# A change to a kernel

A Trainium2 kernel in raw Bass. Each change is traced through the code before it is run; then its result is given, and at the end why.

## The inputs

From the reference program:

~~~python
kernel_name = 'mk_dlrm_tower_d1_rec_r8_2fca9b'
~~~

The reference program's inputs, by name, type and shape:

~~~text
dense_ctx: float32 [512, 16]
ids: int32 [512, 32]
tbl_0: float32 [12500, 256]
tbl_1: float32 [1000, 256]
tbl_2: float32 [1000, 256]
tbl_3: float32 [1250, 256]
tbl_4: float32 [12500, 256]
tbl_5: float32 [12500, 256]
tbl_6: float32 [12500, 256]
tbl_7: float32 [1000, 256]
tbl_8: float32 [12500, 256]
tbl_9: float32 [1000, 256]
tbl_10: float32 [1250, 256]
tbl_11: float32 [1250, 256]
tbl_12: float32 [1000, 256]
tbl_13: float32 [1250, 256]
tbl_14: float32 [1000, 256]
tbl_15: float32 [1000, 256]
tbl_16: float32 [12500, 256]
tbl_17: float32 [1250, 256]
tbl_18: float32 [12500, 256]
tbl_19: float32 [1250, 256]
tbl_20: float32 [12500, 256]
tbl_21: float32 [1250, 256]
tbl_22: float32 [1250, 256]
tbl_23: float32 [1000, 256]
tbl_24: float32 [1000, 256]
tbl_25: float32 [1250, 256]
tbl_26: float32 [1250, 256]
tbl_27: float32 [1250, 256]
tbl_28: float32 [1250, 256]
tbl_29: float32 [1250, 256]
tbl_30: float32 [1000, 256]
tbl_31: float32 [1000, 256]
W_top1: float32 [512, 512]
b_top1: float32 [512]
W_top2: float32 [512, 256]
b_top2: float32 [256]
W_top3: float32 [256, 1]
~~~

## The kernel

This version passes the check below.

~~~python
from contextlib import ExitStack
import concourse.bass as bass
from concourse import mybir
F32 = mybir.dt.float32
I32 = mybir.dt.int32
U8 = mybir.dt.uint8
ALU = mybir.AluOpType
ACT = mybir.ActivationFunctionType
P = 128
FIELDS = 32
QUADS = P // FIELDS
BATCH = 512
DIM = 256
CHUNKS = DIM // P
GROUPS = BATCH // QUADS
SLOTS = FIELDS // QUADS
H1 = 512
H2 = 256
N1 = H1 // P
N2 = H2 // P
DENSE = 16
ROW_BYTES = DIM * 4
LOOKED_UP = FIELDS - 1
HOT_CHUNKS = 8
BLOCK = 128
BLOCKS = BATCH // BLOCK
BLOCK_GROUPS = BLOCK // QUADS
BLOCK_FETCHES = BLOCK_GROUPS - 1
FETCHES = BLOCKS * BLOCK_FETCHES
OWN = QUADS * LOOKED_UP
PAIRS = FETCHES // 2
RING = 24
OCTET = 8
SINGLE = (43, 84, 119)
SP_ROWS = 352
ACT_ROWS = P * len(SINGLE) - SP_ROWS
ACT_ROW_PAIRS = range(20, 36)
LOAD = 32
GATHERED = tuple(n for n in range(FETCHES) if n not in SINGLE)
IDLE_PASSES = 17
def group_of(fetch):
    return fetch + fetch // BLOCK_FETCHES
def groups_by(pair):
    fetches = 2 * pair + 2
    return fetches + fetches // BLOCK_FETCHES
def dots_by_pair():
    at = {}
    for octet in range(GROUPS // OCTET - 1):
        first = next(pair for pair in range(PAIRS + 2) if groups_by(pair - 2) >= OCTET * (octet + 1))
        for n, part in enumerate(((0, 3), (3, 6), (6, 8))):
            at.setdefault(first + n, []).append((octet, part))
    return at
DOTS_AT = dots_by_pair()
BLOCK_READY = {b: 1 + max(pair for pair, work in DOTS_AT.items()
                          for octet, _ in work if octet == (b + 1) * BLOCK_GROUPS // OCTET - 1)
               for b in range(BLOCKS - 1)}
def tower_kernel(nc, ids, single_ids, hot_ids, hot_table, tables, dense, w1, w2, vectors, y):
    hot_rows = hot_table.shape[0] // HOT_CHUNKS
    with ExitStack() as ctx:
        def sb(name, shape, dt=F32):
            return ctx.enter_context(nc.sbuf_tensor(name, shape, dt))
        def psum(name, shape):
            return ctx.enter_context(nc.psum_tensor(name, shape, F32))
        def sem(name):
            return ctx.enter_context(nc.semaphore(name))
        ids_sb = sb("ids_sb", [P, 2, FETCHES], I32)
        idx = sb("idx", [P, FETCHES], I32)
        ident = sb("ident", [P, P])
        rows = sb("rows", [P, RING, DIM])
        single_sb = sb("single_sb", [1, 2, SP_ROWS + ACT_ROWS], I32)
        row_at = sb("row_at", [1, SP_ROWS + ACT_ROWS], I32)
        single_rows = sb("single_rows", [P, len(SINGLE), DIM])
        hot_ids_sb = sb("hot_ids_sb", [P, BATCH], I32)
        hot_number_i = sb("hot_number_i", [P, HOT_CHUNKS], I32)
        hot_number = sb("hot_number", [P, HOT_CHUNKS])
        hot_sb = sb("hot_sb", [P, HOT_CHUNKS, DIM])
        mask = sb("mask", [P, HOT_CHUNKS, BATCH])
        hot_xt = sb("hot_xt", [P, CHUNKS, BATCH])
        xt = sb("xt", [P, 2, 2, CHUNKS, QUADS, FIELDS])
        last_xt = sb("last_xt", [P, 2, CHUNKS, QUADS, FIELDS])
        z = sb("z", [P, SLOTS, BATCH])
        w1_sb = sb("w1_sb", [P, SLOTS, H1])
        w2_sb = sb("w2_sb", [P, N1, H2])
        vec_sb = sb("vec_sb", [P, N1 + 2 * N2])
        h1 = sb("h1", [P, N1, BLOCK])
        h2 = sb("h2", [P, N2, BLOCK])
        y_row = sb("y_row", [1, BATCH])
        single_u8 = single_rows[:].bitcast(U8)
        tables_u8 = tables.rearrange("r d -> (r d)").bitcast(U8)
        b1 = vec_sb[:, 0:N1]
        b2 = vec_sb[:, N1:N1 + N2]
        w3 = vec_sb[:, N1 + N2:N1 + 2 * N2]
        xt_ps = psum("xt_ps", [P, 2, 2, CHUNKS, P])
        gram_ps = psum("gram_ps", [P, 2, OCTET, P])
        act_ps = psum("act_ps", [P, 4, BLOCK])
        dve_ps = psum("dve_ps", [P, 4, BLOCK])
        h1_ps = [act_ps[:, 0, :], dve_ps[:, 0, :], act_ps[:, 1, :], dve_ps[:, 1, :]]
        h2_ps = [act_ps[:, 2, :], dve_ps[:, 2, :]]
        y_ps = dve_ps[0:1, 3, :]
        hot_ps = [act_ps[:].rearrange("p a b -> p (a b)"), dve_ps[:].rearrange("p a b -> p (a b)")]
        ids_loaded = sem("ids_loaded")
        single_loaded = sem("single_loaded")
        hot_ids_loaded = sem("hot_ids_loaded")
        hot_loaded = [sem(f"hot_loaded_{n}") for n in range(2)]
        dense_loaded = sem("dense_loaded")
        w1_loaded = sem("w1_loaded")
        w2_loaded = sem("w2_loaded")
        vec_loaded = sem("vec_loaded")
        idx_ready = sem("idx_ready")
        row_summed = sem("row_summed")
        row_at_ready = sem("row_at_ready")
        ident_zeroed = sem("ident_zeroed")
        ident_ready = sem("ident_ready")
        numbered = sem("numbered")
        number_ready = sem("number_ready")
        mask_ready = sem("mask_ready")
        looked_up = sem("looked_up")
        hot_dve = sem("hot_dve")
        hot_act = sem("hot_act")
        rows_landed = [sem(f"rows_landed_{n}") for n in range(RING)]
        single_landed = [sem(f"single_landed_{n}") for n in range(len(SINGLE))]
        transposed = sem("transposed")
        xt_ready = sem("xt_ready")
        xt_act = sem("xt_act")
        hot_placed = sem("hot_placed")
        hot_placed_last = sem("hot_placed_last")
        gram_done = sem("gram_done")
        z_dve = sem("z_dve")
        z_act = sem("z_act")
        h1_done = sem("h1_done")
        h1_act = sem("h1_act")
        h1_dve = sem("h1_dve")
        h2_done = sem("h2_done")
        h2_act = sem("h2_act")
        h2_dve = sem("h2_dve")
        y_done = sem("y_done")
        y_copied = sem("y_copied")
        y_stored = sem("y_stored")
        z_by_quad = z[:].rearrange("p s (g q) -> p q g s", q=QUADS)
        def copy_dots(copy, quads, first, count, part):
            o, at = first // OCTET, first % OCTET
            pieces = [(q, jq) for q in quads for jq in range(QUADS)][part[0]:part[1]]
            for q, jq in pieces:
                lo = 1 if jq == 0 else 0
                j0 = FIELDS * q + SLOTS * jq
                last = copy(
                    z_by_quad[FIELDS * jq:FIELDS * (jq + 1), q, first:first + count, lo:SLOTS],
                    gram_ps[FIELDS * q:FIELDS * (q + 1), o % 2, at:at + count, j0 + lo:j0 + SLOTS])
            return last
        def copy_own(copy, bank, places):
            return copy(
                xt[:, bank, places].rearrange("p l k q f -> p (l k) q f")[:, :, :, 0:LOOKED_UP],
                xt_ps[:, bank, places, :, 0:OWN].rearrange("p l k (q f) -> p (l k) q f", q=QUADS))
        def copy_shared(copy, bank, place, fetch):
            b, field = divmod(fetch, BLOCK_FETCHES)
            return copy(last_xt[:, b % 2, :, :, field], xt_ps[:, bank, place, :, OWN:P])
        def fetch_rows(engine, kind, lo, hi):
            _, starts = nc.values_load_multi_w_load_instructions(
                row_at[:, lo:hi], engines=[kind], min_val=0, max_val=(tables.shape[0] - 1) * ROW_BYTES,
                skip_runtime_bounds_check_because="each DMA checks its own address against the table's end")
            for n, start in enumerate(starts):
                at, p = divmod(lo + n, P)
                yield engine.dma_start(single_u8[p:p + 1, at, :], tables_u8[bass.ds(start, ROW_BYTES)]
                                       ).then_inc(single_landed[at], 16)
        def block_at(pair, delay):
            for b, ready in BLOCK_READY.items():
                if ready + delay == pair:
                    return b
            return None
        block = ctx.enter_context(nc.Block())
        @block.sync
        def _(sp):
            sp.dma_start(ids_sb[:], ids).then_inc(ids_loaded, 16)
            sp.dma_start(single_sb[:], single_ids).then_inc(single_loaded, 16)
            sp.wait_ge(row_at_ready, 1)
            for lo in range(0, SP_ROWS, LOAD):
                for _ in fetch_rows(sp, mybir.EngineType.SP, lo, min(lo + LOAD, SP_ROWS)):
                    pass
            sp.wait_ge(y_copied, BLOCKS)
            sp.dma_start(y.rearrange("b o -> o b"), y_row[:]).then_inc(y_stored, 16)
            sp.wait_ge(y_stored, 16)
        @block.gpsimd
        def _(pool):
            nc.gpsimd.iota(hot_number_i[:], pattern=[[1, HOT_CHUNKS]], base=0,
                           channel_multiplier=HOT_CHUNKS).then_inc(numbered, 1)
            nc.gpsimd.memset(ident[:], 0.0).then_inc(ident_zeroed, 1)
            pool.wait_ge(ident_zeroed, 1)
            nc.gpsimd.affine_select(out=ident[:], in_=ident[:], compare_op=ALU.not_equal, fill=1.0,
                                    base=0, pattern=[[-1, P]], channel_multiplier=1).then_inc(ident_ready, 1)
            pool.wait_ge(idx_ready, 1)
            for n, fetch in enumerate(GATHERED):
                if n == RING:
                    pool.wait_ge(idx_ready, 2)
                if n >= RING:
                    pool.wait_ge(transposed, GATHERED[n - RING] + 1)
                pool.indirect_dma_start(rows[:, n % RING, :], None, tables,
                                        bass.IndirectOffsetOnAxis(idx[:, fetch:fetch + 1], 0)
                                        ).then_inc(rows_landed[n % RING], 16)
        @block.tensor
        def _(pe):
            def look_up():
                for c in range(HOT_CHUNKS):
                    if c % (HOT_CHUNKS // 2) == 0:
                        pe.wait_ge(hot_loaded[c // (HOT_CHUNKS // 2)], 16)
                    pe.wait_ge(mask_ready, c + 1)
                    for k in range(CHUNKS):
                        last = nc.tensor.matmul(hot_ps[k], hot_sb[0:hot_rows, c, P * k:P * (k + 1)],
                                                mask[0:hot_rows, c, :],
                                                start=(c == 0), stop=(c == HOT_CHUNKS - 1))
                        if c == HOT_CHUNKS - 1:
                            last.then_inc(looked_up, 1)
            def transpose_fetch(fetch, bank, place):
                if fetch in SINGLE:
                    n = SINGLE.index(fetch)
                    x = single_rows[:, n, :]
                    pe.wait_ge(single_landed[n], 16 * P)
                else:
                    n = GATHERED.index(fetch)
                    x = rows[:, n % RING, :]
                    pe.wait_ge(rows_landed[n % RING], 16 * (n // RING + 1))
                for k in range(CHUNKS):
                    last = nc.tensor.transpose(xt_ps[:, bank, place, k, :], x[:, P * k:P * (k + 1)], ident[:])
                last.then_inc(transposed, 1)
            def gram_group(g, group_xt):
                octet = g // OCTET
                if g % OCTET == 0 and octet >= 2:
                    pe.wait_ge(z_dve, octet - 1)
                    pe.wait_ge(z_act, octet - 1)
                for k in range(CHUNKS):
                    x = group_xt[:, k].rearrange("p q f -> p (q f)")
                    last = nc.tensor.matmul(gram_ps[:, octet % 2, g % OCTET, :], x, x,
                                            start=(k == 0), stop=(k == CHUNKS - 1))
                last.then_inc(gram_done, 1)
            def gram_last(b):
                pe.wait_ge(hot_placed_last, b + 1)
                gram_group(BLOCK_GROUPS * (b + 1) - 1, last_xt[:, b % 2])
            def transpose_pair(pair):
                for place in range(2):
                    transpose_fetch(2 * pair + place, pair % 2, place)
            def gram_pair(pair):
                pe.wait_ge(xt_ready, pair + 1)
                pe.wait_ge(hot_placed, pair + 1)
                for place in range(2):
                    fetch = 2 * pair + place
                    gram_group(group_of(fetch), xt[:, pair % 2, place])
                    if (fetch + 1) % BLOCK_FETCHES == 0:
                        gram_last(fetch // BLOCK_FETCHES)
            def h1_part(b, m):
                if m == 0 and b:
                    pe.wait_ge(h2_act, b)
                elif m == 1 and b:
                    pe.wait_ge(y_copied, b)
                elif m >= 2:
                    pe.wait_ge(h1_dve if m % 2 else h1_act, 2 * b + 1)
                for s in range(SLOTS):
                    last = nc.tensor.matmul(h1_ps[m], w1_sb[:, s, P * m:P * (m + 1)],
                                            z[:, s, BLOCK * b:BLOCK * (b + 1)],
                                            start=(s == 0), stop=(s == SLOTS - 1))
                last.then_inc(h1_done, 1)
            def h1_first(b):
                octets = (b + 1) * BLOCK_GROUPS // OCTET
                pe.wait_ge(z_dve, octets)
                pe.wait_ge(z_act, octets)
                if b == 0:
                    pe.wait_ge(dense_loaded, 16)
                    pe.wait_ge(w1_loaded, 16 * SLOTS)
                h1_part(b, 0)
            def h2_all(b):
                if b == 0:
                    pe.wait_ge(w2_loaded, 16)
                pe.wait_ge(h1_act, 2 * b + 2)
                for m in range(N2):
                    for k in range(N1):
                        if m == 0 and k == N1 - 1:
                            pe.wait_ge(h1_dve, 2 * b + 2)
                        last = nc.tensor.matmul(h2_ps[m], w2_sb[:, k, P * m:P * (m + 1)],
                                                h1[:, k, :], start=(k == 0), stop=(k == N1 - 1))
                    last.then_inc(h2_done, 1)
            def y_all(b):
                if b == 0:
                    pe.wait_ge(vec_loaded, 16)
                pe.wait_ge(h2_dve, b + 1)
                for m in reversed(range(N2)):
                    if m == 0:
                        pe.wait_ge(h2_act, b + 1)
                    last = nc.tensor.matmul(y_ps, w3[:, m:m + 1], h2[:, m, :],
                                            start=(m == N2 - 1), stop=(m == 0))
                last.then_inc(y_done, 1)
            def mlp_at(pair):
                for stage, delay in ((h1_first, 0), (lambda b: h1_part(b, 1), 1), (lambda b: h1_part(b, 2), 2),
                                     (lambda b: h1_part(b, 3), 3), (h2_all, 5), (y_all, 7)):
                    b = block_at(pair, delay)
                    if b is not None:
                        stage(b)
            look_up()
            pe.wait_ge(ident_ready, 1)
            transpose_pair(0)
            for pair in range(1, PAIRS - 1):
                transpose_pair(pair)
                gram_pair(pair - 1)
                mlp_at(pair)
            gram_pair(PAIRS - 2)
            transpose_fetch(FETCHES - 2, 1, 0)
            pe.wait_ge(xt_ready, PAIRS)
            pe.wait_ge(hot_placed, PAIRS)
            gram_group(group_of(FETCHES - 2), xt[:, 1, 0])
            transpose_fetch(FETCHES - 1, 0, 0)
            pe.wait_ge(xt_act, 1)
            pe.wait_ge(hot_placed, PAIRS + 1)
            gram_group(group_of(FETCHES - 1), xt[:, 0, 0])
            pe.wait_ge(xt_act, 2)
            gram_last(BLOCKS - 1)
            for _ in range(IDLE_PASSES):
                nc.tensor.transpose(xt_ps[:, 1, 0, 0, :], ident[:], ident[:])
            b = BLOCKS - 1
            h1_first(b)
            for m in range(1, N1):
                h1_part(b, m)
            h2_all(b)
            y_all(b)
        @block.vector
        def _(dve):
            dve.wait_ge(ids_loaded, 16)
            for lo, hi in ((0, RING + 1), (RING + 1, FETCHES)):
                nc.vector.tensor_tensor(idx[:, lo:hi], ids_sb[:, 0, lo:hi], ids_sb[:, 1, lo:hi],
                                        ALU.add).then_inc(idx_ready, 1)
            dve.wait_ge(single_loaded, 16)
            nc.vector.tensor_tensor(row_at[:], single_sb[:, 0, :], single_sb[:, 1, :],
                                    ALU.add).then_inc(row_summed, 1)
            dve.wait_ge(row_summed, 1)
            nc.vector.tensor_scalar(row_at[:], row_at[:], ROW_BYTES, None, ALU.mult).then_inc(row_at_ready, 1)
            dve.wait_ge(numbered, 1)
            nc.vector.tensor_copy(hot_number[:], hot_number_i[:]).then_inc(number_ready, 1)
            dve.wait_ge(number_ready, 1)
            dve.wait_ge(hot_ids_loaded, 16)
            for c in range(HOT_CHUNKS):
                nc.vector.tensor_scalar(mask[0:hot_rows, c, :], hot_ids_sb[0:hot_rows, :],
                                        hot_number[0:hot_rows, c:c + 1], None, ALU.is_equal).then_inc(mask_ready, 1)
            dve.wait_ge(looked_up, CHUNKS)
            nc.vector.tensor_copy(hot_xt[:, 1, :], hot_ps[1]).then_inc(hot_dve, 1)
            def copy_pair(pair):
                dve.wait_ge(transposed, 2 * pair + 2)
                for place in range(2):
                    copy_shared(nc.vector.tensor_copy, pair % 2, place, 2 * pair + place)
                copy_own(nc.vector.tensor_copy, pair % 2, slice(0, 2)).then_inc(xt_ready, 1)
            def dots(first, count, part):
                dve.wait_ge(gram_done, first + count)
                return copy_dots(nc.vector.tensor_copy, (0, 1), first, count, part)
            def dots_at(pair):
                for octet, part in DOTS_AT.get(pair, ()):
                    last = dots(OCTET * octet, OCTET, part)
                    if part[1] == 8:
                        last.then_inc(z_dve, 1)
            def h1_relu(b, m):
                dve.wait_ge(h1_done, N1 * b + m + 1)
                nc.vector.tensor_scalar(h1[:, m, :], h1_ps[m], b1[:, m:m + 1], 0.0,
                                        ALU.add, ALU.max).then_inc(h1_dve, 1)
            def h2_relu(b):
                dve.wait_ge(h2_done, N2 * b + 2)
                nc.vector.tensor_scalar(h2[:, 1, :], h2_ps[1], b2[:, 1:2], 0.0,
                                        ALU.add, ALU.max).then_inc(h2_dve, 1)
            def y_copy(b):
                dve.wait_ge(y_done, b + 1)
                nc.vector.tensor_copy(y_row[:, BLOCK * b:BLOCK * (b + 1)], y_ps).then_inc(y_copied, 1)
            def mlp_at(pair):
                for stage, delay in ((lambda b: h1_relu(b, 1), 2), (lambda b: h1_relu(b, 3), 4),
                                     (h2_relu, 6), (y_copy, 8)):
                    b = block_at(pair, delay)
                    if b is not None:
                        stage(b)
            for pair in range(PAIRS - 1):
                copy_pair(pair)
                if pair == 2:
                    dve.wait_ge(vec_loaded, 16)
                dots_at(pair)
                mlp_at(pair)
            dots_at(PAIRS - 1)
            dots_at(PAIRS)
            octet = GROUPS - OCTET
            dve.wait_ge(transposed, FETCHES - 1)
            copy_shared(nc.vector.tensor_copy, 1, 0, FETCHES - 2)
            copy_own(nc.vector.tensor_copy, 1, slice(0, 1)).then_inc(xt_ready, 1)
            dots(octet, OCTET // 2, (0, 8))
            dots(octet + OCTET // 2, OCTET // 2, (0, 8)).then_inc(z_dve, 1)
            b = BLOCKS - 1
            h1_relu(b, 1)
            h1_relu(b, 3)
            h2_relu(b)
            y_copy(b)
        @block.scalar
        def _(act):
            act.dma_start(hot_ids_sb[0:hot_rows, :], hot_ids.to_broadcast([hot_rows, BATCH])
                          ).then_inc(hot_ids_loaded, 16)
            hot_by_row = hot_table.rearrange("(p c) d -> p c d", c=HOT_CHUNKS)
            for n in range(2):
                half = slice(n * HOT_CHUNKS // 2, (n + 1) * HOT_CHUNKS // 2)
                act.dma_start(hot_sb[0:hot_rows, half, :], hot_by_row[:, half, :]).then_inc(hot_loaded[n], 16)
            act.dma_start(vec_sb[:], vectors).then_inc(vec_loaded, 16)
            act.dma_start(z[0:FIELDS, 0, :], dense).then_inc(dense_loaded, 16)
            act.wait_ge(looked_up, 1)
            nc.scalar.copy(hot_xt[:, 0, :], hot_ps[0]).then_inc(hot_act, 1)
            def place_hot(pair):
                if pair >= 2:
                    act.wait_ge(gram_done, groups_by(pair - 2))
                for place in range(2):
                    s = QUADS * group_of(2 * pair + place)
                    last = nc.scalar.copy(xt[:, pair % 2, place, :, :, LOOKED_UP], hot_xt[:, :, s:s + QUADS])
                last.then_inc(hot_placed, 1)
            def place_hot_last(b):
                if b >= 2:
                    act.wait_ge(gram_done, BLOCK_GROUPS * (b - 1))
                s = QUADS * (BLOCK_GROUPS * (b + 1) - 1)
                nc.scalar.copy(last_xt[:, b % 2, :, :, LOOKED_UP], hot_xt[:, :, s:s + QUADS]
                               ).then_inc(hot_placed_last, 1)
            def load_weights(pair):
                if pair < SLOTS:
                    act.wait_ge(transposed, 2 * pair + 2)
                    act.dma_start(w1_sb[:, pair, :], w1[:, pair, :]).then_inc(w1_loaded, 16)
                elif pair == SLOTS:
                    act.dma_start(w2_sb[:], w2.rearrange("(k p) n -> p k n", p=P)).then_inc(w2_loaded, 16)
            def all_rows():
                for lo in range(SP_ROWS, SP_ROWS + ACT_ROWS, LOAD):
                    yield from fetch_rows(act, mybir.EngineType.Activation, lo,
                                          min(lo + LOAD, SP_ROWS + ACT_ROWS))
            rows_left = all_rows()
            def some_rows(pair):
                if pair in ACT_ROW_PAIRS:
                    if pair == ACT_ROW_PAIRS[0]:
                        act.wait_ge(row_at_ready, 1)
                    for _ in range(ACT_ROWS // len(ACT_ROW_PAIRS)):
                        next(rows_left)
            def dots(first, count, part):
                act.wait_ge(gram_done, first + count)
                return copy_dots(nc.scalar.copy, (2, 3), first, count, part)
            def dots_at(pair):
                for octet, part in DOTS_AT.get(pair, ()):
                    last = dots(OCTET * octet, OCTET, part)
                    if part[1] == 8:
                        last.then_inc(z_act, 1)
            def h1_relu(b, m):
                act.wait_ge(h1_done, N1 * b + m + 1)
                nc.scalar.activation(h1[:, m, :], h1_ps[m], ACT.Relu, bias=b1[:, m:m + 1]).then_inc(h1_act, 1)
            def h2_relu(b):
                act.wait_ge(h2_done, N2 * b + 1)
                nc.scalar.activation(h2[:, 0, :], h2_ps[0], ACT.Relu, bias=b2[:, 0:1]).then_inc(h2_act, 1)
            def mlp_at(pair):
                for stage, delay in ((lambda b: h1_relu(b, 0), 1), (lambda b: h1_relu(b, 2), 3), (h2_relu, 6)):
                    b = block_at(pair, delay)
                    if b is not None:
                        stage(b)
            act.wait_ge(hot_act, 1)
            act.wait_ge(hot_dve, 1)
            place_hot(0)
            place_hot_last(0)
            for pair in range(PAIRS - 1):
                if pair + 1 < PAIRS - 1:
                    place_hot(pair + 1)
                if 2 * pair % BLOCK_FETCHES in (6, 7) and pair > BLOCK_FETCHES // 2:
                    place_hot_last(2 * pair // BLOCK_FETCHES)
                load_weights(pair)
                if pair == 2:
                    act.wait_ge(vec_loaded, 16)
                dots_at(pair)
                mlp_at(pair)
                some_rows(pair)
            for n, (bank, done) in enumerate(((1, PAIRS - 3), (0, PAIRS - 2))):
                dots_at(PAIRS - 1 + n)
                act.wait_ge(gram_done, groups_by(done))
                s = QUADS * group_of(FETCHES - 2 + n)
                nc.scalar.copy(xt[:, bank, 0, :, :, LOOKED_UP], hot_xt[:, :, s:s + QUADS]).then_inc(hot_placed, 1)
            octet = GROUPS - OCTET
            dots(octet, OCTET // 2, (0, 4))
            act.wait_ge(transposed, FETCHES)
            copy_own(nc.scalar.copy, 0, slice(0, 1)).then_inc(xt_act, 1)
            copy_shared(nc.scalar.copy, 0, 0, FETCHES - 1).then_inc(xt_act, 1)
            dots(octet, OCTET // 2, (4, 8))
            dots(octet + OCTET // 2, OCTET // 2, (0, 8)).then_inc(z_act, 1)
            b = BLOCKS - 1
            h1_relu(b, 0)
            h1_relu(b, 2)
            h2_relu(b)
def interaction_weights(w_top1):
    import numpy as np
    out = np.zeros((QUADS, FIELDS, SLOTS, w_top1.shape[1]), w_top1.dtype)
    i, j = np.triu_indices(FIELDS, k=1)
    out[j // SLOTS, i, j % SLOTS] = w_top1[:len(i)]
    out[0, :DENSE, 0] = w_top1[len(i):]
    return out.reshape(P, SLOTS, -1)
def kernel(**inputs):
    import numpy as np
    import concourse.bacc as bacc
    from concourse.bass_utils import run_bass_kernel_spmd
    a = {name: np.asarray(x) for name, x in inputs.items()}
    tables = [a[f"tbl_{f}"] for f in range(FIELDS)]
    starts = np.cumsum([0] + [len(t) for t in tables[:-1]]).astype(np.int32)
    sample = np.zeros((P, FETCHES), np.int64)
    field = np.zeros((P, FETCHES), np.int64)
    for fetch in range(FETCHES):
        b, shared_field = divmod(fetch, BLOCK_FETCHES)
        sample[:OWN, fetch] = QUADS * group_of(fetch) + np.arange(OWN) // LOOKED_UP
        field[:OWN, fetch] = np.arange(OWN) % LOOKED_UP
        sample[OWN:, fetch] = BLOCK * (b + 1) - QUADS + np.arange(QUADS)
        field[OWN:, fetch] = shared_field
    ids = np.stack([a["ids"][sample, field], starts[field]], axis=1)
    dense = np.zeros((FIELDS, BATCH), a["dense_ctx"].dtype)
    dense[:DENSE] = a["dense_ctx"].T
    arrays = {
        "ids": np.ascontiguousarray(ids),
        "single_ids": np.ascontiguousarray(ids[:, :, list(SINGLE)].transpose(1, 2, 0).reshape(1, 2, -1)),
        "hot_ids": np.ascontiguousarray(a["ids"][:, LOOKED_UP]).reshape(1, BATCH),
        "hot_table": np.ascontiguousarray(tables[LOOKED_UP]),
        "tables": np.concatenate(tables, axis=0),
        "dense": dense,
        "w1": interaction_weights(a["W_top1"]),
        "w2": np.ascontiguousarray(a["W_top2"]),
        "vectors": np.ascontiguousarray(np.concatenate(
            [a[n].reshape(-1, P) for n in ("b_top1", "b_top2", "W_top3")], axis=0).T),
    }
    nc = bacc.Bacc("TRN2", target_bir_lowering=False, num_devices=1)
    args = [nc.dram_tensor(name, x.shape, mybir.dt.from_np(x.dtype), kind="ExternalInput").ap()
            for name, x in arrays.items()]
    y = nc.dram_tensor("y", (BATCH, 1), F32, kind="ExternalOutput").ap()
    tower_kernel(nc, *args, y)
    run = run_bass_kernel_spmd(nc, [arrays], core_ids=[0])
    return run.results[0]["y"]
~~~

## The check

Each version is built for the chip and then run in the instruction-level simulator with its race detector on. The run must end, and the outputs must be finite and agree with the reference within bounds. A version can fail by a data race, a semaphore race, a deadlock, NaN or inf, wrong values, a read of memory that it has not written, or a refusal by the build. The simulator fills memory that was never written with NaN and refuses most reads of bytes that still belong to an earlier tile.

## Change 1, to the kernel above

~~~diff
--- before.py
+++ after.py
@@ -91,7 +91,7 @@
         b2 = vec_sb[:, N1:N1 + N2]
         w3 = vec_sb[:, N1 + N2:N1 + 2 * N2]
         xt_ps = psum("xt_ps", [P, 2, 2, CHUNKS, P])
-        gram_ps = psum("gram_ps", [P, 2, OCTET, P])
+        gram_ps = psum("gram_ps", [P, 2, 2 * OCTET, FIELDS])
         act_ps = psum("act_ps", [P, 4, BLOCK])
         dve_ps = psum("dve_ps", [P, 4, BLOCK])
         h1_ps = [act_ps[:, 0, :], dve_ps[:, 0, :], act_ps[:, 1, :], dve_ps[:, 1, :]]
@@ -142,7 +142,7 @@
             pieces = [(q, jq) for q in quads for jq in range(QUADS)][part[0]:part[1]]
             for q, jq in pieces:
                 lo = 1 if jq == 0 else 0
-                j0 = FIELDS * q + SLOTS * jq
+                j0 = SLOTS * jq
                 last = copy(
                     z_by_quad[FIELDS * jq:FIELDS * (jq + 1), q, first:first + count, lo:SLOTS],
                     gram_ps[FIELDS * q:FIELDS * (q + 1), o % 2, at:at + count, j0 + lo:j0 + SLOTS])
@@ -227,9 +227,10 @@
                     pe.wait_ge(z_dve, octet - 1)
                     pe.wait_ge(z_act, octet - 1)
                 for k in range(CHUNKS):
-                    x = group_xt[:, k].rearrange("p q f -> p (q f)")
-                    last = nc.tensor.matmul(gram_ps[:, octet % 2, g % OCTET, :], x, x,
-                                            start=(k == 0), stop=(k == CHUNKS - 1))
+                    for q in range(QUADS):
+                        x = group_xt[:, k, q, :]
+                        last = nc.tensor.matmul(gram_ps[FIELDS * q:FIELDS * (q + 1), octet % 2, g % OCTET, :], x, x,
+                                                start=(k == 0), stop=(k == CHUNKS - 1))
                 last.then_inc(gram_done, 1)
             def gram_last(b):
                 pe.wait_ge(hot_placed_last, b + 1)
~~~

### Trace

1. The diff, hunk by hunk.
- Hunk 1: `gram_ps` goes from `[P, 2, OCTET, P]` to `[P, 2, 2 * OCTET, FIELDS]`; it touches PSUM size and bank placement.
- Hunk 2: `j0` in `copy_dots` drops `FIELDS * q`; it touches the columns that VectorE and ScalarE read from `gram_ps`.
- Hunk 3: `gram_group` issues four 32×32 matmuls per chunk `k`, each into partitions `32q:32q+32`, in place of one 128×128 matmul. `gram_done` stays on the last matmul.

2. Bank layout. `xt_ps` is 2·2·2·128·4 = 4096 bytes, two banks. `gram_ps` was 2·8·128·4 = 8192 bytes, two banks per half. It is now 2·16·32·4 = 4096 bytes, with each `octet % 2` half 16·32·4 = 2048 bytes, one bank. `act_ps` and `dve_ps` are 2048 bytes each. Every size is a whole number of banks, and the total falls from eight banks to six. Slots 0..7 use bytes 0..1023 of each half; slots 8..15 are never touched.

3. Values read. Before, quad q of sample group g was the diagonal block at rows `32q..`, columns `32q..`. Now `x = group_xt[:, k, q, :]` is [128, 32], and `x.T @ x` lands at partitions `32q:32q+32`, columns 0..31. For q=2, jq=3: `j0` = 24, columns 24..31, partitions 64..95. For jq=0: columns 1..7. All these bytes are written by the group's matmuls, so the indices agree.

4. Operand legality. `last_xt[:, b % 2][:, k, q, :]` and `xt[:, pair % 2, place][:, k, q, :]` are contiguous fp32 rows from partition 0. Outputs start at 0, 32, 64, 96. The Trainium skill's "TensorE: Matmul & The Clock Gate" allows column tiles at those starts and measures a 4×4 packing; it also notes a quadrant-3 bug in its XBUS table. All four matmuls share row tile 0 with K=128. A refusal at partition 96 is a minor risk.

5. Do interleaved groups clear each other's written-bits? Order: k=0 with start for q=0..3, then k=1 for q=0..3. A start clears the bank only on the quadrant written, so q=1's start leaves q=0's bits set. The next group's start clears bits, not data, of finished groups. Sums are correct.

6. Do TensorE and a reader meet in one bank in the steady loop? Octet o is read after `wait_ge(gram_done, first + count)` = 8(o+1), while TensorE writes octet o+1 in the other bank. Octet o+2 waits `z_dve` and `z_act` ≥ o+1 (o=0: g=16 waits for 1; o=13: g=120 waits for 14). VectorE reads quads (0, 1), ScalarE (2, 3): different quadrants of one bank. This loop is closed by those waits.

7. The tail. `octet = GROUPS - OCTET` = 120, half 15 % 2 = 1. `dots(octet, OCTET // 2, ...)` waits `gram_done` ≥ 124 and reads slots 0..3. Groups 124..127 write slots 4..7. Before the change each slot was 512 bytes, so slots 0..3 filled one bank and slots 4..7 the next. Now each slot is 128 bytes, and slots 0..7 share one bank on all four quadrants.

8. What orders groups 124..127 against these reads? `group_of(f)` = f + 3 for f ≥ 93, so groups 123 and 124 are fetches 120 and 121, both in `gram_pair(PAIRS - 2)` = `gram_pair(60)`. `gram_done` reaches 124 when group 123 ends, and group 124 follows with no wait between. Group 125 (fetch 122) waits `xt_ready` ≥ 62 and `hot_placed` ≥ 62. On VectorE, `copy_own(...).then_inc(xt_ready, 1)` gives 62, and the very next call is `dots(octet, OCTET // 2, (0, 8))`. So TensorE starts group 125 into slot 5, quadrants 0 and 1 first, just as VectorE begins eight reads of slots 0..3 in quadrants 0 and 1. No semaphore follows those reads until the second `dots` raises `z_dve`, which needs `gram_done` ≥ 128.

9. ScalarE has the same gap: `dots(octet, OCTET // 2, (0, 4))` is not ordered against group 125, and `(4, 8)` comes after both `xt_act` increments that release groups 126 and 127. The Trainium skill's "PSUM — Partial Sum Buffer" states that a TensorE write and another engine's read in one bank and quadrant collide even at disjoint columns.

10. Remaining places. No wait or increment was removed, and `gram_done` still rises once per group to 128; matmuls complete in program order, so the increment on the last covers all eight. No deadlock arises.

11. Weighing. Values, written-bits and counts hold. A build refusal would come first but has little support. The unordered TensorE write and VectorE/ScalarE read in the last octet's single bank exist on every schedule, though at disjoint addresses. The forecast is a data race in the form of a PSUM bank conflict in the tail.

Verdict before the run: it fails with a data race (chance of passing: 20 in 100).

### Result

The version failed with a data race.

~~~text
PsumBankConflict: PSUM bank conflict (core 0): PE WRITE(gram_ps) and the earlier DVE READ(gram_ps) both use PSUM bank 3, partitions 0-31, and nothing orders them: the earlier instruction is DVE instruction #335 and engine PE is only synchronized with DVE instructions through #331.
Prior Instruction I-3870 : DVE TensorCopy out=[dt.float32@z_set+393696:[[4096, 32], [4, 4], [512, 8]]] in=[dt.float32@gram_ps_set+536:[[1024, 32], [32, 4], [1, 8]]] 
Current Instruction I-3306 :  PE Matmult wait:S[hot_placed]>=62 out=[dt.float32@gram_ps_set+672:[[1024, 32], [1, 32]]] in=[dt.float32@xt_set+512:[[1024, 128], [1, 32]], dt.float32@xt_set+512:[[1024, 128], [1, 32]]] start_tensor_calc=True stop_tensor_calc=False tile_size=(128, 32) tile_position=(0, 0) 
~~~

## Trying a fix

Steps 7 and 8 already found this fault. The PE write at `gram_ps` 672 = 512 + 5·32 is group 125's slot 5, behind `hot_placed` >= 62. DVE #335 reads from 536 = 512 + 24, slots 0 to 3, quadrant 0, jq = 3; PE knows DVE only through #331. Step 9 names ScalarE's twin.

~~~diff
--- before.py
+++ after.py
@@ -92,5 +92,5 @@
         w3 = vec_sb[:, N1 + N2:N1 + 2 * N2]
         xt_ps = psum("xt_ps", [P, 2, 2, CHUNKS, P])
-        gram_ps = psum("gram_ps", [P, 2, 2 * OCTET, FIELDS])
+        gram_ps = psum("gram_ps", [P, 3, 2 * OCTET, FIELDS])
         act_ps = psum("act_ps", [P, 4, BLOCK])
         dve_ps = psum("dve_ps", [P, 4, BLOCK])
@@ -138,6 +138,8 @@
         y_stored = sem("y_stored")
         z_by_quad = z[:].rearrange("p s (g q) -> p q g s", q=QUADS)
+        def gram_bank(g):
+            return 2 if g >= GROUPS - OCTET // 2 else g // OCTET % 2
         def copy_dots(copy, quads, first, count, part):
-            o, at = first // OCTET, first % OCTET
+            bank, at = gram_bank(first), first % OCTET
             pieces = [(q, jq) for q in quads for jq in range(QUADS)][part[0]:part[1]]
             for q, jq in pieces:
@@ -146,5 +148,5 @@
                 last = copy(
                     z_by_quad[FIELDS * jq:FIELDS * (jq + 1), q, first:first + count, lo:SLOTS],
-                    gram_ps[FIELDS * q:FIELDS * (q + 1), o % 2, at:at + count, j0 + lo:j0 + SLOTS])
+                    gram_ps[FIELDS * q:FIELDS * (q + 1), bank, at:at + count, j0 + lo:j0 + SLOTS])
             return last
         def copy_own(copy, bank, places):
@@ -230,5 +232,5 @@
                     for q in range(QUADS):
                         x = group_xt[:, k, q, :]
-                        last = nc.tensor.matmul(gram_ps[FIELDS * q:FIELDS * (q + 1), octet % 2, g % OCTET, :], x, x,
+                        last = nc.tensor.matmul(gram_ps[FIELDS * q:FIELDS * (q + 1), gram_bank(g), g % OCTET, :], x, x,
                                                 start=(k == 0), stop=(k == CHUNKS - 1))
                 last.then_inc(gram_done, 1)
~~~

Groups 124 to 127 now write a third bank, so the early reads of groups 120 to 123 on both engines share no bank with them. The last `dots` reads that bank after `gram_done` reaches 128. PSUM use becomes 2 + 3 + 1 + 1 = 7 of eight banks. Writer and reader choose the bank by one function, and all counts stay. What remains is a fault hidden in the column-tiled matmuls or in the tail after the reported stop, which looks unlikely. Chance of passing: 91 in 100.

The patched version passed the check.

The run confirms the patch in the simulator; the patched version was not run on a chip. It cures the fault rather than quieting the check: groups 124 to 127 lie in a bank that no early read touches, and no wait is added. It gives up one of the two banks that the change had freed, seven being used in place of six. ScalarE's tail reads are covered by the same `gram_bank`, and the printed code shows no other place to mend.

## Why change 1 failed

The rule is in the message and in the Trainium skill's "PSUM — Partial Sum Buffer": a TensorE write and another engine's read in one bank and quadrant collide even at disjoint columns. Before the change, 512-byte slots protected the tail without any wait: 0..3 and 4..7 lay in different banks. A chip would be harmed when the two accesses overlap, with an error status and wrong reads.

The trace in hindsight. The forecast was right. Steps 7 and 8 decided it, and they hold. Step 8 left group 124 open; it is ordered, since VectorE first waits `transposed` ≥ 123 and ScalarE `gram_done` ≥ 125. Step 4's doubt about partition 96 is settled for the build, which accepted it. Step 5's sums agree in the simulator for the patched version, which keeps that matmul order; on a chip, not run. Step 9's ScalarE conflict is not in the message, and the patched version does not have it.

To carry over. When a change shrinks the slots of a PSUM tensor, recompute which slots share a bank, and check each place that reads some slots while matmuls still write others, such as a tail that drains half an octet early. Ordering is needed per bank and quadrant, not per address.
